# A change to a kernel

A Trainium2 kernel in raw Bass. Each change is traced through the code before it is run; then its result is given, and at the end why.

## The inputs

From the reference program:

~~~python
kernel_name = 'mk_decoder_preln_d1_seqx_r4_457c2c'
~~~

The reference program's inputs, by name, type and shape:

~~~text
x: float32 [4, 512, 512]
itok_BxS_13_99985: int32 [4, 512]
ctx_2048: float32 [4, 512, 512]
L0_attn_w_qkv: float32 [512, 6144]
L0_attn_w_gates: float32 [512, 16]
L0_attn_w_out: float32 [2048, 512]
L0_ffn_gate_w: float32 [8, 512]
L0_ffn_expert_gate: float32 [8, 352, 512]
L0_ffn_expert_up: float32 [8, 352, 512]
L0_ffn_expert_down: float32 [8, 512, 352]
L0_ffn_shared_gate: float32 [704, 512]
L0_ffn_shared_up: float32 [704, 512]
L0_ffn_shared_down: float32 [512, 704]
~~~

## The kernel

This version passes the check below. Parts that the changes do not touch are left out, as marked.

~~~python
from contextlib import ExitStack
import concourse.bass as bass
from concourse import mybir
F32 = mybir.dt.float32
F32R = mybir.dt.float32r
ALU = mybir.AluOpType
ACT = mybir.ActivationFunctionType
P = 128
BATCH, SEQ, D = 4, 512, 512
T = BATCH * SEQ
KC = D // P
TILES = T // P
TB = SEQ // P
# ... lines 14 to 17 left out
PCOLS = sum(SEQ - P * j for j in range(TB))
BLOCK = 32
POFF = {0: 0, 1: SEQ, 3: 2 * SEQ - P, 2: 2 * SEQ}
# ... lines 21 to 31 left out
SHARED = 2 * INNER
# ... lines 33 to 35 left out
SC = -(-SHARED // P)
GROUPS = HEADS // TB
U = HEADS * BATCH
CT_COLS = TOKEN_EXPERTS * KC * D
SH_COLS, SH_REST = D, SHARED - D
SH_WIDTH = 2 * D + -(-(2 * SH_REST + EXPERTS) // 64) * 64
SH_UP_COLS, SH_DOWN_COLS = KC * SH_WIDTH, SC * D
UP, DOWN = KC * 2 * INNER, IC * D
EXP_AT = CT_COLS + SH_UP_COLS + SH_DOWN_COLS
# ... lines 45 to 47 left out
def build(nc, x, token_ids, wqk_in, wv_in, wgates, wo_in, pre, out):
    with ExitStack() as ctx:
# ... lines 50 to 52 left out
        class Region:
            def __init__(self, start):
                self.at = start
            def __call__(self, name, shape, dt=F32):
# ... lines 57 to 59 left out
                if dt == F32R:
                    self.at += (OPERANDS - self.at) % OPERAND_ALIGN
                t = nc.alloc_sbuf_tensor_at(name, shape, dt, offset=self.at)
                self.at += -(-size // ALIGN) * ALIGN
# ... lines 64 to 66 left out
        bank = [ctx.enter_context(nc.psum_tensor(f"bank{i}", [P, 512], F32)) for i in range(8)]
        sb = Region(SBUF0)
        resid = sb("resid", [P, TILES, D])
        ident = sb("ident", [P, P])
        earlier = sb("earlier", [P, P])
# ... lines 72 to 83 left out
        rows_at = sb.at
        rows = sb("rows", [P, TB, D])
        xT_odd = Region(rows_at)("xT_odd", [P, 2, KC, P], F32R)
        first_region = sb.at
        store = sb("store", [P, TOKEN_EXPERTS, 2, KC, D], F32R)
        ct_hi, ct_lo = store[:, :, 0], store[:, :, 1]
        xnT = [(store[:, at, 0], store[:, at, 1]) for at in (0, 2)]
        wv = store[:, 3]
        wv_hi, wv_lo = wv[:, 0], wv[:, 1]
        sb = Region(first_region)
        x3_late = sb("x3_late", [P, PT, D])
        routing_at = sb.at
        weights_at = first_region + 4 * TILES * D
        sb = Region(weights_at)
        expert_w = sb("expert_w", [P, 2, 2 * (UP + DOWN)], F32R)
        second_region = weights_at + 4 * 2 * (UP + DOWN)
        sb = Region(second_region)
# ... lines 101 to 104 left out
        raw_at = sb.at
# ... lines 106 to 111 left out
        assert sb.at <= nc.sbuf_usable_end
        early_acts = Region(raw_at)("early_acts", [P, LATE_FROM - 1 - EARLY_FROM, SHARED])
        mid_acts = Region(weights_at)("mid_acts", [P, EARLY_FROM - FULL_STEPS, SHARED])
        sb = Region(second_region + 4 * 2 * (UP + DOWN))
        aT_hi_late = sb("aT_hi_late", [P, SC, P], F32R)
        aT_lo_late = sb("aT_lo_late", [P, SC, P], F32R)
        assert sb.at <= second_region + 4 * 2 * KC * SH_WIDTH
        sb = Region(first_region)
# ... lines 120 to 122 left out
        assert sb.at <= routing_at
        sb = Region(second_region)
# ... lines 125 to 128 left out
        class Routing:
            def __init__(self, name, at):
                self.region = sb = Region(at)
# ... lines 132 to 138 left out
        sb = by_router.region
# ... lines 140 to 160 left out
        assert sb.at <= weights_at
        def x3(t):
            return x3_early[:, t, :] if t < PT else x3_late[:, t - PT, :]
        sb = Region(second_region)
        xn = rows
        causal = sb("causal", [P, 2, P])
        gate_den = sb("gate_den", [P, TILES, HEADS])
        denom = sb("denom", [P, TB])
        factor = sb("factor", [P, 2, TB])
        wqk = sb("wqk", [P, 2, 2, KC, DH], F32R)
        wqk_hi, wqk_lo = wqk[:, :, 0], wqk[:, :, 1]
        wo = sb("wo", [P, 2, 2, D], F32R)
# ... lines 173 to 179 stand in the diff
        whole, past_first, past_second, step_first, step_second = (
            by_id.region(n, [P, TOKEN_EXPERTS]) for n in ("whole", "past_first", "past_second", "step_first", "step_second"))
        class_of = by_id.region("class_of", [P, XTILES, CLASSES - 1])
        xrows = sb("xrows", [P, TB, D])
        assert by_id.region.at <= sb.at
        probs = sb("probs", [P, PCOLS])
        p_hi = sb("p_hi", [P, PCOLS], F32R)
        p_lo = sb("p_lo", [P, PCOLS], F32R)
        assert sb.at <= raw_at
# ... lines 189 to 193 left out
        pre_at = sb.at
# ... lines 195 to 200 left out
        assert sb_pre.at <= nc.sbuf_usable_end
        zeros = sb("zeros", [P, D])
        assert sb.at <= nc.sbuf_usable_end
# ... lines 204 to 208 left out
        xs = nc.dram_tensor("xs", (XTILES * P, D), F32, kind="Internal").ap()
        xs_out = nc.dram_tensor("xs_out", (XTILES * P, D), F32, kind="Internal").ap()
        x3_rows = nc.dram_tensor("x3_rows", (T + P, D), F32, kind="Internal").ap()
        names = """x_tile0 x_tile1 x_tile2 x_tile3 x_loaded const_ready ln_eps ln_rstd xn_ready xr_ready x3_ready xnT_ready xnT_hi_done xnT_lo_done
        wg_loaded wg_hi_done wg_split gateT_ready gateT_copied gate_ready gate_sum gate_exp wv_first0 wv_first1 wv_first2 wv_first3
        wqk_loaded wv_loaded wo_loaded wqk_hi_done wv_hi_done wo_hi_done wqk_split wv_split wv_split_dve wo_split
        wqk_stored wv_stored wo_stored wq_cached wk_cached wv_cached wo_cached0 wo_cached1
# ... lines 216 to 222 stand in the diff
        logits_read minus_max exp_router
        up_loaded down_loaded
        """ + " ".join(f"{ph}_{n}" for ph in "xse" for n in ("xT_ready", "xT_hi", "xT_lo", "up", "silu", "act", "aT_ready", "aT_hi", "aT_lo", "y", "y_out"))
        names += " " + " ".join(f"{n}{j}" for n in ("x_row", "e_row", "x_y_stored") for j in range(2))
        S = {n: sem(n) for n in names.split()}
        scat = [S[f"scat{i}"] for i in range(TB)]
        gath = [S[f"gath{i}"] for i in range(PT)]
        XT, AT, YB, X_LAST = 4, 5, 7, 6
        NSUMS = SEQ // BLOCK * (P // BLOCK) * TB
        sums = bank[6][:, 0:NSUMS].rearrange("p (c a j) -> p c a j", a=P // BLOCK, j=TB)
        totals = bank[6][0:BLOCK, NSUMS:NSUMS + SEQ // BLOCK]
# ... lines 234 to 236 left out
        SH_BANKS = ((0, SH_COLS), (SH_COLS, SH_COLS), (2 * SH_COLS, 2 * SH_REST + EXPERTS))
# ... lines 238 to 254 left out
            first, end = -(-start // 4), stop // 4
            for g in range(start, 4 * first):
                step(g // 4, g % 4)
            with engine.Fori(first, end) as i:
                for j in range(4):
                    step(i, j)
            for g in range(4 * end, stop):
                step(g // 4, g % 4)
# ... lines 263 to 268 stand in the diff
        FIRST_GROUPS = ((0, 2), (2, 3), (3, 4))
        FIRST_V = (0, 1, 5, 7)
        WARM = 24
        LN_LAST = 2 * BATCH + len(FIRST_GROUPS) - 1
        WG_LO = 32
        LN_X, LN_IN = 2, 5
        XN_TURN = LN_IN + 5
        def v_tile(u):
# ... lines 277 to 281 left out
        LAST_PARTS = ((0, SEQ), (SEQ, SEQ), (2 * SEQ, 2 * P))
# ... lines 283 to 296 left out
        def triple(out_ap, a_hi, a_lo, b_hi, b_lo, first, last):
            nc.tensor.matmul(out_ap, a_hi, b_hi, start=first, stop=False)
            nc.tensor.matmul(out_ap, a_hi, b_lo, start=False, stop=False)
            return nc.tensor.matmul(out_ap, a_lo, b_hi, start=False, stop=last)
# ... lines 301 to 347 left out
        def _(sp):
# ... lines 349 to 387 left out
            def fill(rows_of, done, at, tiles):
                sp.dma_start(rows_of.rearrange("(t p) d -> p t d", p=P)[:, at:at + tiles, :],
# ... lines 390 to 396 left out
            fills = [(xs, "zero_filled_x", at) for at in range(0, XTILES, ZTILES)]
            sp.wait_ge(S["zeros_ready"], 1)
            for u in range(U):
# ... lines 400 to 447 left out
                if 2 <= u < 2 + len(fills):
                    rows_of, done, at = fills[u - 2]
                    fill(rows_of, done, at, min(ZTILES, rows_of.shape[0] // P - at))
# ... lines 451 to 502 left out
            def load_expert(e):
                at = EXP_AT + e * (UP + DOWN)
# ... lines 505 to 508 left out
                for part, used, lo, n in (("up", "e_xT_ready", 0, UP), ("down", "e_aT_ready", UP, DOWN)):
# ... lines 510 to 513 left out
                    sp.dma_start(plain(expert_w[:, e % 2, 2 * lo:2 * lo + 2 * n].rearrange("p (l n) -> p l n", l=2)),
                                 pre_parts[:, :, at + lo:at + lo + n]).then_inc(S[f"{part}_loaded"], 16)
# ... lines 516 to 532 left out
            sp.dma_start(ov[:, late, :], resid[:, late, :]).then_inc(S["stored"], 16)
            for n in range(LATE_AT):
# ... lines 535 to 541 left out
                sp.dma_start(ov[:, PLACES[n], :], resid[:, PLACES[n], :]).then_inc(S["stored"], 16)
# ... lines 543 to 552 left out
        def _(pool):
# ... lines 554 to 596 left out
            def mask(u):
                pool.wait_ge(S["exp_done"], u + 1)
                for diagonal in (probs[:, 0:2 * SEQ].rearrange("p (a c) -> p a c", a=2)[:, :, 0:P],
                                 probs[:, POFF[3]:POFF[3] + 2 * P].rearrange("p (a c) -> p a c", a=2)):
                    nc.gpsimd.tensor_tensor(diagonal, diagonal, causal[:, :, :], ALU.mult).then_inc(S["masked"], 1)
# ... lines 602 to 605 left out
            for u in range(U):
                b, h = divmod(u, HEADS)
                if u:
                    mask(u - 1)
                    pool.wait_ge(S["p_lo_done"], u)
# ... lines 611 to 632 left out
            nc.gpsimd.tensor_tensor(probs[:, 0:P], probs[:, 0:P], causal[:, 0, :], ALU.mult).then_inc(S["masked"], 1)
# ... lines 634 to 636 left out
            pool.wait_ge(S["y_added"], U * TB)
            for i in range(TB):
                pool.wait_ge(scat[i], 16 * BATCH)
            pieces = [(to[:, k:k + n, :], part, first + k * to.shape[2]) for to, part, first, n in (
                (sh_up_hi, 0, CT_COLS, 1), (sh_up_lo, 1, CT_COLS, 1),
                (sh_down_hi, 0, CT_COLS + SH_UP_COLS, SC // 2), (sh_down_lo, 1, CT_COLS + SH_UP_COLS, SC // 2)) for k in range(0, to.shape[1], n)]
            pool.wait_ge(S["pre_stored"], 16 * PRE_JOBS)
            for n, (to, part, first) in enumerate(pieces):
                pool.wait_ge(S["x_xT_ready"], n + 7)
                flat = plain(to.rearrange("p k n -> p (k n)"))
                half = flat.shape[1] // 2
                for at in (0, half):
                    nc.gpsimd.dma_start(flat[:, at:at + half], pre_parts[:, part, first + at:first + at + half]).then_inc(S["sh_loaded"], 16)
# ... lines 650 to 681 left out
            def add_rows(g):
# ... lines 683 to 685 left out
                nc.gpsimd.indirect_dma_start(out, bass.IndirectOffsetOnAxis(ids_e[:, g:g + 1], 0), x3_early[:, g % E_ROWS, :], None, compute_op=ALU.add).then_inc(S["e_added"], 16)
# ... lines 687 to 692 left out
            pool.wait_ge(S["stored"], 16 * (LATE_AT + 1))
# ... lines 694 to 698 left out
        def _(act):
# ... lines 700 to 740 left out
                nc.scalar.activation(gateT[:, :], bank[3][:, :], ACT.Copy).then_inc(S["gateT_copied"], 1)
            def gate_exp(b):
                act.wait_ge(S["gate_sum"], 2 * b + 2)
                of = gate_den[:, TB * b:TB * b + TB, :]
                nc.scalar.activation(of, of, ACT.Exp, scale=-1.0).then_inc(S["gate_exp"], 1)
            def softmax_part(u):
                if u:
# ... lines 748 to 754 stand in the diff
            def softmax_last():
                u = U - 1
                act.wait_ge(S["p_lo_done"], u)
# ... lines 758 to 763 stand in the diff
            def o_part(u):
                act.wait_ge(S["pv_ready"], u + 1)
                if u >= 2:
                    act.wait_ge(S["y_ready"], TB * (u - 1))
                nc.scalar.activation(o_hi[:, u % 2, :], bank[5][:, :], ACT.Copy).then_inc(S["o_hi_done"], 1)
            high_v(0, 0)
            high_v(0, 1)
# ... lines 771 to 784 left out
            for u in range(U):
# ... lines 786 to 791 left out
                if u:
                    act.wait_ge(S["s_ready"], u)
                nc.scalar.activation(q_hi[:, :], bank[0][:, :], ACT.Copy).then_inc(S["qk_hi_done"], 1)
# ... lines 795 to 797 left out
                nc.scalar.activation(k_hi[:, :], bank[1][:, :], ACT.Copy).then_inc(S["qk_hi_done"], 1)
# ... lines 799 to 832 left out
            def aT_high_last():
                act.wait_ge(S["x_aT_ready"], XTILES)
                for n, (c0, c1) in enumerate(LAST_PARTS_X):
# ... lines 836 to 942 left out
        def _(dve):
            steps = [0]
            def link(instruction):
                steps[0] += 1
                instruction.then_inc(S["step"], 1)
                dve.wait_ge(S["step"], steps[0])
            def ln_stats(n, t):
                link(nc.vector.bn_stats(stats[:, t % TB, :], resid[:, t, :]))
            def ln_eps(n, tiles=range(TB), lo=0, hi=TB):
# ... lines 952 to 954 left out
                nc.vector.tensor_scalar(vareps[:, lo:hi], meanvar[:, lo:hi, 1], EPS, None, ALU.add).then_inc(S["ln_eps"], 1)
# ... lines 956 to 960 left out
            def turn(tile, to=bank[XT]):
                return nc.vector.transpose(to[:, :], tile.rearrange("p (a y k) -> p k a y", a=QUADS, y=BLOCK))
            def count(w, prefix, prefix_done):
# ... lines 964 to 968 left out
                link(nc.vector.tensor_tensor_scan(running[:, 0:n], restart[:, 0:n], prefix[:, n:2 * n], 0.0, ALU.mult, ALU.add))
                link(nc.vector.tensor_tensor(ahead[:, 0:n], running[:, 0:n], prefix[:, n:2 * n], ALU.subtract))
                nc.vector.tensor_tensor(ahead[:, 0:n], ahead[:, 0:n], prefix[:, 0:n], ALU.add).then_inc(prefix_done, 1)
            def route_ends(w):
# ... lines 973 to 978 left out
                link(nc.vector.tensor_reduce(full[:, 0:experts], by(above), mybir.AxisListType.X, ALU.add))
                link(nc.vector.tensor_scalar(full[:, :], full[:, :], 1.0, None, ALU.max))
                link(nc.vector.tensor_tensor_scan(upto[:, 0:experts], ones[:, 0:experts], full[:, 0:experts], 0.0, ALU.mult, ALU.add))
                link(nc.vector.tensor_tensor(base[:, 0:experts], upto[:, 0:experts], full[:, 0:experts], ALU.subtract))
                link(nc.vector.tensor_scalar(base[:, 0:experts], base[:, 0:experts], float(P), None, ALU.mult))
            def route_slots(w, prefix_done, c):
                by = lambda a: a[:, 0:NE].rearrange("p (e t) -> p e t", e=EXPERTS)
                if c == 0:
                    dve.wait_ge(prefix_done, 1)
                    link(nc.vector.tensor_tensor(by(w.places), by(w.ahead), w.base[:, 0:EXPERTS].unsqueeze(2).to_broadcast([P, EXPERTS, TILES]), ALU.add))
                link(nc.vector.tensor_tensor(w.above[:, 0:NE], w.places[:, 0:NE], choice[c][:, 0:NE], ALU.mult))
                link(nc.vector.tensor_reduce(w.slot_f[:, :], w.above[:, 0:NE].rearrange("p (e t) -> p t e", e=EXPERTS), mybir.AxisListType.X, ALU.add))
                link(nc.vector.tensor_copy(slot_e[:, c, :], w.slot_f[:, :]))
            def route_tiles(w, tiles, tile_expert):
# ... lines 993 to 996 left out
                link(nc.vector.tensor_reduce(w.tile_f[:, 0:tiles], owners, mybir.AxisListType.X, ALU.add))
# ... lines 998 to 1010 left out
            def classes_x():
# ... lines 1012 to 1017 left out
                link(nc.vector.tensor_reduce(w.full[:, 0:E4], by(w.above), mybir.AxisListType.X, ALU.add))
                link(nc.vector.tensor_scalar(places, places, float(P - 1), None, ALU.add))
                link(nc.vector.tensor_tensor(by(w.above), per_expert(by(w.running)[:, :, TILES - TB - 1]), each(places), ALU.is_gt))
                link(nc.vector.tensor_reduce(class_len[:, 0:E4], by(w.above), mybir.AxisListType.X, ALU.add))
# ... lines 1022 to 1024 left out
            def class_places():
                E4 = TOKEN_EXPERTS
                link(nc.vector.tensor_tensor_scan(class_end[:, :], ones[:, 0:CLASSES], class_len[:, :], 0.0, ALU.mult, ALU.add))
# ... lines 1028 to 1030 left out
                link(nc.vector.tensor_scalar(past_second[:, :], past_first[:, :], float(P), None, ALU.add))
# ... lines 1032 to 1035 left out
            def slots_x():
# ... lines 1037 to 1040 left out
                link(nc.vector.tensor_tensor(by(w.places), by(w.ahead), per_expert(class_base[:, 0:E4]), ALU.add))
                for past, more in ((past_first, step_first), (past_second, step_second)):
                    link(nc.vector.tensor_tensor(by(w.above), by(w.ahead), per_expert(past[:, :]), ALU.is_ge))
                    link(nc.vector.tensor_tensor(by(w.above), by(w.above), per_expert(more[:, :]), ALU.mult))
                    link(nc.vector.tensor_tensor(w.places[:, 0:n], w.places[:, 0:n], w.above[:, 0:n], ALU.add))
                link(nc.vector.tensor_tensor(w.above[:, 0:n], w.places[:, 0:n], w.chosen[:, 0:n], ALU.mult))
                link(nc.vector.tensor_reduce(w.slot_f[:, :], w.above[:, 0:n].rearrange("p (e t) -> p t e", e=E4), mybir.AxisListType.X, ALU.add))
                link(nc.vector.tensor_copy(slot_x[:, :], w.slot_f[:, :]))
            def tiles_x():
# ... lines 1050 to 1052 left out
                link(nc.vector.tensor_reduce(tile_f, class_of[:, :, :], mybir.AxisListType.X, ALU.add))
                for k in (1, 2):
                    link(nc.vector.tensor_scalar(class_of[:, :, 0], class_of[:, :, k * TOKEN_EXPERTS - 1], float(-TOKEN_EXPERTS), None, ALU.mult))
                    link(nc.vector.tensor_tensor(tile_f, tile_f, class_of[:, :, 0], ALU.add))
                nc.vector.tensor_copy(expert_x[:, :], tile_f).then_inc(S["route_x_done"], 1)
            def route_x(u):
# ... lines 1059 to 1061 left out
                elif u == 2:
                    dve.wait_ge(S["prefix_read"], 1)
                    classes_x()
                elif u == 3:
                    class_places()
                elif u == 4:
                    slots_x()
                elif u == 5:
                    tiles_x()
            def turn_xn(t, to, u):
                dve.wait_ge(S["tanh_done"], 3 * u - 2)
                dve.wait_ge(S[f"xn_turned{t % TB // 2}"], 32 * QUADS * (t // TB))
                turn(xn[:, t % TB, :], bank[to]).then_inc(S["xnT_ready"], 1)
# ... lines 1075 to 1079 left out
            def v_low(n, of):
# ... lines 1081 to 1083 left out
                nc.vector.tensor_tensor(lo, bank[of][:, :], hi.bitcast(F32), ALU.subtract).then_inc(S["v_lo_done"], 1)
# ... lines 1085 to 1087 left out
            def y_add(u, i, of=7):
                dve.wait_ge(S["y_ready"], TB * u + i + 1)
                dve.wait_ge(S["factor_done"], u + 1)
                row = resid[:, TB * (u // HEADS) + i, :]
                nc.vector.scalar_tensor_tensor(out=row, in0=bank[of][:, :], scalar=factor[:, u % 2, i:i + 1], in1=row,
                                               op0=ALU.mult, op1=ALU.add).then_inc(S["y_added"], 1)
            def p_part(u):
                if u:
                    dve.wait_ge(S["pv_ready"], u)
                dve.wait_ge(S["masked"], 2 * u + 2)
                link(nc.vector.tensor_copy(p_hi[:, :], probs[:, :]))
                nc.vector.tensor_tensor(p_lo[:, :], probs[:, :], p_hi[:, :].bitcast(F32), ALU.subtract).then_inc(S["p_lo_done"], 1)
            def p_last():
                u = U - 1
                dve.wait_ge(S["pv_ready"], u)
                for i, (lo, n) in enumerate(LAST_PARTS):
                    for j in ((), (1, 3), (2,))[i]:
                        dve.wait_ge(S["exp_done"], u + 1 + i)
                        diagonal = probs[:, POFF[j]:POFF[j] + P]
                        nc.vector.tensor_tensor(diagonal, diagonal, causal[:, 0, :], ALU.mult).then_inc(S["masked"], 1)
                    dve.wait_ge(S["masked"], 2 * u + (1, 3, 4)[i])
                    link(nc.vector.tensor_copy(p_hi[:, lo:lo + n], probs[:, lo:lo + n]))
                    nc.vector.tensor_tensor(p_lo[:, lo:lo + n], probs[:, lo:lo + n], p_hi[:, lo:lo + n].bitcast(F32), ALU.subtract).then_inc(S["p_lo_done"], 1)
# ... lines 1111 to 1128 stand in the diff
                    last = nc.vector.tensor_tensor(denom[rows_of, :], totals.rearrange("p (t a) -> p t a", a=P // BLOCK)[:, :, a], gate_den[rows_of, TB * b:TB * b + TB, h], ALU.mult)
                link(last)
                nc.vector.reciprocal(factor[:, u % 2, :], denom[:, :]).then_inc(S["factor_done"], 1)
            def gate_add(b):
                dve.wait_ge(S["gate_ready"], b + 1)
                of = gate_den[:, TB * b:TB * b + TB, :]
                turned = bank[4][:, :].rearrange("p (t h) -> p t h", t=TB)
                nc.vector.tensor_copy(of, turned[:, :, 0:HEADS]).then_inc(S["gate_sum"], 1)
                dve.wait_ge(S["gate_sum"], 2 * b + 1)
                nc.vector.tensor_tensor(of, turned[:, :, WG_LO:WG_LO + HEADS], of, ALU.add).then_inc(S["gate_sum"], 1)
            def gate_plus(b):
                dve.wait_ge(S["gate_exp"], b + 1)
                of = gate_den[:, TB * b:TB * b + TB, :]
                link(nc.vector.tensor_scalar(of, of, 1.0, None, ALU.add))
# ... lines 1143 to 1159 left out
            first_eps(1)
            low_v(0, 2)
            ln_apply(1, 2, xn[:, 2, :], "xn_ready")
            first_stats(3)
            first_eps(2)
            xnT_low(2, FIRST_BANKS[2])
            ln_apply(2, 3, xn[:, 3, :], "xn_ready")
            v_low(0, FIRST_V[0])
# ... lines 1168 to 1174 stand in the diff
            for u in range(U):
                b, h = divmod(u, HEADS)
                if xnT_slot(u) is not None:
                    turn_xn(xnT_slot(u), 2, u)
                lo_part(q_lo[:, :], bank[0][:, :], q_hi[:, :], "qk_hi_done", "q_lo_done", 2 * u + 1)
                if u >= 2:
                    y_add(u - 2, 0)
                if u:
# ... lines 1183 to 1187 left out
                lo_part(k_lo[:, :], bank[1][:, :], k_hi[:, :], "qk_hi_done", "k_lo_done", 2 * u + 2)
# ... lines 1189 to 1208 left out
                        dve.wait_ge(S["x_loaded"], 16 * (BATCH - 1))
                    for i in range(2 * (h - LN_IN), 2 * (h - LN_IN) + 2):
                        ln_stats(ln, TB * (b + 1) + i)
                    if h == LN_IN + 1:
                        ln_eps(ln)
                        ln += 1
                if u:
                    o_low(u - 1)
# ... lines 1217 to 1223 stand in the diff
                if b and LN_X + 2 <= h < LN_X + 4:
                    for i in range(2 * (h - LN_X - 2), 2 * (h - LN_X - 2) + 2):
                        if b > 1:
                            dve.wait_ge(scat[i], 16 * (b - 1))
                        ln_apply(ln - 1, TB * (b - 1) + i, xrows[:, i, :], "xr_ready")
                if b + 1 < BATCH and LN_IN + 2 <= h < LN_IN + 4:
                    for i in range(2 * (h - LN_IN - 2), 2 * (h - LN_IN - 2) + 2):
                        dve.wait_ge(S["xnT_ready"], TB * b + i + 1)
# ... lines 1232 to 1235 left out
            def ln_stats_x(first, end):
                dve.wait_ge(S["y_added"], TB * U)
# ... lines 1238 to 1259 left out
            def shared_add(n):
# ... lines 1261 to 1264 left out
                nc.vector.tensor_tensor(row, bank[y_bank(n)][:, :], row, ALU.add).then_inc(S["s_y_out"], 1)
            def step(ph, g, j=0, first=False, last=False, between=None):
# ... lines 1267 to 1278 left out
                if between:
                    between()
# ... lines 1281 to 1284 left out
                for n, (c0, c1) in enumerate(parts):
# ... lines 1286 to 1290 left out
            def add_x(t):
                dve.wait_ge(gath[t % PT], 16 * (t // PT) + 16)
                row = resid[:, t, :]
                nc.vector.tensor_tensor(row, row, x3(t), ALU.add).then_inc(S["x_added"], 1)
            def stats_3(t):
                dve.wait_ge(S["x_added"], t + 1)
                ln_stats(0, t)
                for k, group in enumerate(LN_GROUPS):
# ... lines 1299 to 1308 left out
            y_factors(U - 2)
# ... lines 1310 to 1315 left out
            step("x", 0, first=True, between=lambda: sum_keys(U - 1))
            y_factors(U - 1)
            y_add(U - 1, 0, TAIL_BANKS[1][0])
            step("x", 1, between=last_y)
# ... lines 1320 to 1336 left out
            step("x", XTILES - 1, last=True, between=lambda: apply_3(0))
# ... lines 1338 to 1367 left out
            def below_max(t0, t1):
                dve.wait_ge(S["logits_read"], t1)
                part = by_tile(logits, t0, t1)
                link(nc.vector.tensor_reduce(row_max[:, t0:t1], part, mybir.AxisListType.X, ALU.max))
                nc.vector.tensor_tensor(part, part, over(row_max[:, t0:t1], t1 - t0), ALU.subtract).then_inc(S["minus_max"], 1)
            def find_best(n, t0, t1):
                dve.wait_ge(S["exp_router"], n)
                part = by_tile(logits, t0, t1)
                link(nc.vector.tensor_reduce(row_sum[:, t0:t1], part, mybir.AxisListType.X, ALU.add))
# ... lines 1377 to 1384 left out
            def choose(t0, t1):
                of = slice(t0, t1)
                link(nc.vector.tensor_copy(best_f[:, of, :], best_at[:, of, 0:TOPK]))
                link(nc.vector.tensor_tensor(row_sum[:, of], best[:, of, 0], best[:, of, 1], ALU.add))
                link(nc.vector.tensor_scalar(row_sum[:, of], row_sum[:, of], 1e-20, None, ALU.add))
# ... lines 1390 to 1412 left out
            def read_table():
# ... lines 1414 to 1416 left out
                link(nc.vector.scalar_tensor_tensor(out=ids_f[:, 1, :], in0=table[:, 0:ETILES], scalar=-1.0, in1=ids_f[:, 0, :], op0=ALU.add, op1=ALU.add))
                nc.vector.tensor_copy(ids_e[:, :], ids_f[:, 1, :]).then_inc(S["ids_ready"], 1)
                link(nc.vector.tensor_copy(weights_e[:, :], table[:, ETABLE:ETABLE + ETILES]))
                link(nc.vector.tensor_tensor(weights_e[:, :], table[:, 2 * ETABLE:2 * ETABLE + ETILES], weights_e[:, :], ALU.add))
            def tables():
# ... lines 1422 to 1424 left out
                link(nc.vector.tensor_scalar(loads_e[:, :], w.tile_f[:, :], 16.0, 16.0, ALU.mult, ALU.add))
                owners, tile_f = w.tile_of[:, :, :], w.tile_f
                link(nc.vector.tensor_reduce(tile_f[:, :], owners[:, :, 0::2], mybir.AxisListType.X, ALU.add))
                link(nc.vector.tensor_reduce(odd_f[:, :], owners[:, :, 1::2], mybir.AxisListType.X, ALU.add))
                nc.vector.tensor_tensor(place_e[:, :], tile_f[:, :], odd_f[:, :], ALU.subtract).then_inc(S["route_e_done"], 1)
            dve.wait_ge(S["zeros_ready"], 3)
            for g in range(TILES):
# ... lines 1432 to 1434 left out
                elif g == 1:
# ... lines 1436 to 1438 left out
                elif g == 2:
                    take_x(9, 10, 11)
                elif g == 3:
                    apply_3(3)
                    take_x(12, 13)
                elif g == 4:
                    take_x(14, 15)
                elif g == 5:
                    apply_3(4)
                elif g == FIRST_ROUTED:
                    below_max(0, FIRST_ROUTED)
                elif g == FIRST_ROUTED + 1:
                    find_best(1, 0, FIRST_ROUTED)
                elif g == TILES - 2:
# ... lines 1453 to 1458 left out
            nc.vector.tensor_tensor(by_router.chosen[:, :], choice[0][:, :], choice[1][:, :], ALU.add).then_inc(S["chosen_ready"], 1)
# ... lines 1460 to 1495 left out
            step("e", ETILES - 1, last=True, between=lambda: aT_low_s(LATE_AT))
# ... lines 1497 to 1501 left out
        def _(pe):
            def count_ahead(chosen, to, n):
                pe.wait_ge(S["chosen_ready"], n)
                nc.tensor.matmul(to[:, 0:NE], earlier[:, :], chosen[:, :], start=True, stop=True)
                nc.tensor.matmul(to[:, NE:2 * NE], ones[:, :], chosen[:, :], start=True, stop=True).then_inc(S["prefix_ready"], 1)
            def transpose_xn(t, to):
                pe.wait_ge(S["xn_ready"], t + 1)
                for k in range(KC):
                    last = nc.tensor.transpose(bank[to][:, k * P:k * P + P], every(xn[:, t % TB, :], k), ident[:, :])
# ... lines 1511 to 1522 left out
            def project(c, b, to, ready):
                hi, lo = xnT[b % 2]
                for k in range(KC):
                    last = triple(to[:, :], wqk_hi[:, c, k, :], wqk_lo[:, c, k, :], hi[:, k, :], lo[:, k, :], k == 0, k == KC - 1)
                last.then_inc(S[ready], 1)
            def v_product(n, to, between=None):
                g, t = divmod(n, TB)
                hi, lo = (a[:, :, t * P:t * P + P] for a in xnT[g // GROUPS % 2])
                for k in range(KC):
                    if k == KC // 2 and between:
                        between()
                    last = triple(to[:, :], hi[:, k, :], lo[:, k, :], wv_hi[:, k, :], wv_lo[:, k, :], k == 0, k == KC - 1)
                last.then_inc(S["vt_ready"], 1)
            def first_v_products(between):
                hi, lo = xnT[0]
                for k in range(KC):
# ... lines 1539 to 1542 left out
                    if k == KC - 1:
                        between()
                    for n in range(2):
# ... lines 1546 to 1548 left out
                        last = triple(bank[FIRST_V[n]][:, :], hi[:, k, of], lo[:, k, of], wv_hi[:, k, :], wv_lo[:, k, :], k == 0, k == KC - 1)
                        if k == KC - 1:
                            last.then_inc(S["vt_ready"], 1)
            def warm_up():
                for _ in range(WARM):
                    nc.tensor.transpose(bank[FIRST_V[-1]][:, 0:P], ident[:, :], ident[:, :])
            def scores(u):
                pe.wait_ge(S["q_lo_done"], u + 1)
                pe.wait_ge(S["k_lo_done"], u + 1)
# ... lines 1558 to 1565 stand in the diff
                    if v < HEADS:
                        pe.wait_ge(S["wqk_split"], 2 * v + c + 1)
                    else:
                        pe.wait_ge(S["wk_cached" if c else "wq_cached"], 16 * (v - HEADS + 1))
                elif part == "wv":
                    if v < GROUPS:
                        pe.wait_ge(S["wv_split"], KC * (v + 1) - 1)
                    else:
                        pe.wait_ge(S["wv_cached"], 16 * (v - GROUPS + 1))
                elif v < HEADS:
# ... lines 1576 to 1578 left out
            def values(u, parts=1):
                pe.wait_ge(S["p_lo_done"], u + 1)
                pe.wait_ge(S["v_lo_done"], TB * (u // TB) + TB)
                if u:
                    pe.wait_ge(S["o_lo_done"], u)
                g, c = divmod(u, TB)
                hi, lo = (a[:, :, c * DH:c * DH + DH] for a in v_of[g % 2])
                for j in range(TB):
                    n = SEQ - P * j
                    if parts > 1 and j:
                        pe.wait_ge(S["p_lo_done"], u + (1, 2, 3, 3)[j])
                    last = triple(bank[5][:, P * j:], hi[:, j, :], lo[:, j, :],
                                  p_hi[:, POFF[j]:POFF[j] + n], p_lo[:, POFF[j]:POFF[j] + n], j == 0, j == TB - 1)
                last.then_inc(S["pv_ready"], 1)
            def output(u, i, to=7):
                pe.wait_ge(S["o_lo_done"], u + 1)
                weights_ready("wo", u)
                triple(bank[to][:, :], o_hi[:, u % 2, i * P:i * P + P], o_lo[:, u % 2, i * P:i * P + P], wo_hi[:, u % 2, :], wo_lo[:, u % 2, :], True, True).then_inc(S["y_ready"], 1)
            def output_in_turn(u, i):
                if u == 0 and i == 0:
                    pe.wait_ge(S["prefix_read"], 1)
                if TB * u + i:
                    pe.wait_ge(S["y_added"], TB * u + i)
# ... lines 1602 to 1613 left out
            for u in range(U):
# ... lines 1615 to 1617 left out
                pe.wait_ge(S["v_lo_done"], v_before(u))
                if u:
                    pe.wait_ge(S["q_lo_done"], u)
                if h == 0:
                    pe.wait_ge(S["xnT_lo_done"], TB * b + TB)
                if u and third_bank(u - 3) == 0:
                    pe.wait_ge(S["y_added"], TB * (u - 3) + 3)
                project(0, b, bank[0], "q_ready")
                if u >= 2:
                    output_in_turn(u - 2, 0)
                if u == 0:
                    transpose_gates(0)
                weights_ready("wqk", u, 1)
                if u:
                    pe.wait_ge(S["k_lo_done"], u)
                project(1, b, bank[1], "k_ready")
                if u >= 2:
                    output_in_turn(u - 2, 1)
                if u == 0:
                    count_ahead(by_id.chosen, bank[7], 1)
                t = xnT_slot(u)
                if gates_slot(u):
                    pe.wait_ge(S["tanh_done"], 3 * u)
                    pe.wait_ge(S["xnT_lo_done"], TB * (b + 1) + TB)
                    gates(gates_slot(u))
                n = v_tile(u)
                if n is not None:
                    weights_ready("wv", n // TB)
                    pe.wait_ge(S["xnT_lo_done"], TB * (n // TB // GROUPS) + n % TB + 1)
                    pe.wait_ge(S["q_lo_done"], u + 1)
# ... lines 1648 to 1652 left out
                if n is None and u >= 2:
                    pe.wait_ge(S["q_lo_done"], u + 1)
# ... lines 1655 to 1666 left out
                if n is None and u >= 2:
                    pe.wait_ge(S["y_added"], TB * (u - 2) + 2)
                    output(u - 2, 3)
            pe.wait_ge(S["q_lo_done"], U)
            pe.wait_ge(S["k_lo_done"], U)
            pe.wait_ge(S["y_added"], TB * (U - 3) + 3)
# ... lines 1673 to 1681 left out
            def up(ph, g, products, first, between=None, to=0):
# ... lines 1683 to 1685 left out
                for j, (hi, lo) in enumerate(products):
                    if j and between:
                        between()
                    for k in range(KC):
                        last = triple(bank[to + j][:, 0:WIDTH[ph]], xT_hi[:, k, :], xT_lo[:, k, :], hi(k), lo(k), k == 0, k == KC - 1)
                last.then_inc(S[f"{ph}_up"], 1)
            def down(ph, g, hi, lo, second, between=None, to=YB, parts=None):
# ... lines 1693 to 1695 left out
                for c in range(NCH[ph]):
                    w = chunk(ph, c)[1]
                    if c == NCH[ph] - 1 and between:
                        between()
                    for n, (c0, _) in enumerate(parts):
                        if c == c0:
                            pe.wait_ge(S[f"{ph}_aT_lo"], len(aT_parts(ph)) * g + n + 1)
                    last = triple(bank[to][:, :], aT_hi[0:w, c, :], aT_lo[0:w, c, :], hi(c, w), lo(c, w), c == 0, c == NCH[ph] - 1)
# ... lines 1704 to 1727 left out
            def x_step(i, j, last=False, second=True, rows_next=0):
# ... lines 1729 to 1733 left out
                if not second:
                    pe.wait_ge(S["y_added"], TB * (U - 1) + 1)
# ... lines 1736 to 1740 left out
            values(U - 1, len(LAST_PARTS))
            pe.wait_ge(S["ct_loaded"], 16 * TOKEN_EXPERTS)
            pe.wait_ge(S["y_added"], TB * (U - 2))
            up("x", 0, [matrix(0)], True, to=X_FIRST)
            transpose_rows_x(1)
            for i in range(TB - 1):
                pe.wait_ge(S["y_added"], TB * (U - 2) + TAIL_BANKS[1][i] + 1)
# ... lines 1748 to 1754 left out
            down("x", XTILES - 1, *matrix(XTILES - 1), False, to=X_LAST, parts=LAST_PARTS_X)
            pe.wait_ge(S["sh_loaded"], 16 * SH_PIECES)
            def up_s(g, between=None):
                pe.wait_ge(S["s_xT_lo"], g + 1)
                hi, lo = xT_of(g)
                for j in range(3):
                    if g and j != 1:
                        pe.wait_ge(S["s_act"], 2 * g - 1 + j // 2)
                    at, n = SH_BANKS[j]
                    of = slice(at, at + n)
                    for k in range(KC):
                        last = triple(bank[j][:, 0:n], hi[:, k, :], lo[:, k, :], sh_up_hi[:, k, of], sh_up_lo[:, k, of], k == 0, k == KC - 1)
                    if j:
                        last.then_inc(S["s_up"], 1)
                    if j == 0 and between:
                        between()
# ... lines 1771 to 1780 left out
            def down_s(n, between={}):
# ... lines 1782 to 1784 left out
                to = bank[y_bank(n)]
                for c in range(SC - 1):
                    if c in between:
                        between[c]()
                    if c in (0, KC):
                        pe.wait_ge(S["s_aT_lo"], 3 * n + 1 + c // KC)
                    triple(to[:, :], hi[:, c, :], lo[:, c, :], sh_down_hi[:, c, :], sh_down_lo[:, c, :], c == 0, False)
                pe.wait_ge(S["s_aT_lo"], 3 * n + 3)
                if SC - 1 in between:
                    between[SC - 1]()
                nc.tensor.matmul(to[:, :], hi[:, SC - 1, :], sh_down_hi[:, SC - 1, :], start=False, stop=False)
                nc.tensor.matmul(to[:, :], hi[:, SC - 1, :], sh_down_lo[:, SC - 1, :], start=False, stop=True).then_inc(S["s_y"], 1)
# ... lines 1797 to 1804 left out
            def e_up(g, p, first=False, between=None):
                products = [[lambda k, at=part + c * INNER: expert_w[:, bass.ds(p, 1), at + 2 * INNER * k:at + 2 * INNER * k + INNER].rearrange("p a n -> p (a n)")
                             for part in (0, UP)] for c in range(2)]
                up("e", g, products, first, between)
            def e_down(g, p, second, between=None):
                down("e", g, *[lambda c, w, at=part: expert_w[0:w, bass.ds(p, 1), at + c * D:at + c * D + D].rearrange("p a n -> p (a n)")
                               for part in (2 * UP, 2 * UP + DOWN)], second, between)
# ... lines 1812 to 1843 left out
            for n in range(FULL_STEPS, LATE_AT):
                if n == FULL_STEPS + 2:
                    count_ahead(by_router.chosen, bank[3], 2)
                between = {2: lambda: transpose_act_s(n + 1)}
                if n == LATE_AT - 3:
                    between[4] = slot_table
                if n == LATE_AT - 1:
                    between = {2: first_rows_e, SC - 2: first_up_e}
                down_s(n, between)
# ... lines 1853 to 1860 left out
            at = place(last - 1)
            e_up(last, place(last))
            transpose_act_s(LATE_AT)
            e_down(last - 1, at, True)
            at = place(last)
            transpose_act("e", last)
            down_s(LATE_AT, {KC: lambda: transpose_act_s(LATE_AT + 1)})
            e_down(last, at, True)
            down_s(LATE_AT + 1, {KC: lambda: transpose_act_s(LATE_AT + 2)})
            down_s(LATE_AT + 2)
def kernel(x, itok_BxS_13_99985, ctx_2048, L0_attn_w_qkv, L0_attn_w_gates, L0_attn_w_out, L0_ffn_gate_w, L0_ffn_expert_gate, L0_ffn_expert_up, L0_ffn_expert_down, L0_ffn_shared_gate, L0_ffn_shared_up, L0_ffn_shared_down):
# ... lines 1872 to 1882 left out
    halves = [m[of] for of in (slice(0, SH_COLS), slice(SH_COLS, SHARED)) for m in (f(L0_ffn_shared_gate), f(L0_ffn_shared_up))] + [f(L0_ffn_gate_w)]
    sh_up = np.zeros((D, SH_WIDTH), np.float32)
    sh_up[:, :2 * SHARED + EXPERTS] = np.concatenate(halves, 0).T
# ... lines 1886 to 1904 left out
    return r.results[0]["out"][:T].reshape(BATCH, SEQ, D)
~~~

## The check

Each version is built for the chip and then run in the instruction-level simulator with its race detector on. The run must end, and the outputs must be finite and agree with the reference within bounds. A version can fail by a data race, a semaphore race, a deadlock, NaN or inf, wrong values, a read of memory that it has not written, or a refusal by the build. The simulator fills memory that was never written with NaN and refuses most reads of bytes that still belong to an earlier tile.

## Change 1, to the kernel above

~~~diff
--- before.py
+++ after.py
@@ -173,7 +173,9 @@
         wo_hi, wo_lo = wo[:, :, 0], wo[:, :, 1]
         o_hi = sb("o_hi", [P, 2, SEQ], F32R)
         o_lo = sb("o_lo", [P, 2, SEQ], F32R)
-        q_hi, q_lo, k_hi, k_lo = (sb(n, [P, SEQ], F32R) for n in ("q_hi", "q_lo", "k_hi", "k_lo"))
+        q = sb("q", [P, 2, SEQ], F32R)
+        q_hi, q_lo = q[:, 0, :], q[:, 1, :]
+        k_hi, k_lo = (sb(n, [P, SEQ], F32R) for n in ("k_hi", "k_lo"))
         by_id = Routing("by_id", sb.at)
         ids_ge = by_id.region("ids_ge", [P, TOKEN_EXPERTS + 1, TILES])
         class_len, class_end, class_base = (by_id.region(f"class_{n}", [P, CLASSES]) for n in ("len", "end", "base"))
@@ -216,7 +218,7 @@
         pre_loaded pre_hi pre_lo pre_stored
         q_ready k_ready vt_ready s_ready pv_ready y_ready
         qk_hi_done v_hi_done o_hi_done tanh_done exp_done
-        q_lo_done k_lo_done v_lo_done p_lo_done o_lo_done sums_zeroed keys_summed factor_done y_added masked stored
+        q_lo_done k_lo_done v_lo_done p_lo_done o_lo_done keys_summed last_scores_added factor_done y_added masked stored
         ids_loaded zeros_ready zero_filled_x spare_filled step prefix_ready prefix_read prefix_e_read chosen_ready route_x_done route_e_done
         ct_loaded sh_loaded late_loaded0 late_loaded1 late_loaded2 late_stored
         scat0 scat1 scat2 scat3 gath0 gath1 gath2 gath3 gath4 gath5 gath6 gath7 x_added table_ready ids_ready xn_stored0 xn_stored1 xn_turned0 xn_turned1 x3_stored0 x3_stored1 x3_turned0 x3_turned1 e_added sh_zeroed
@@ -263,6 +265,7 @@
         TURNED_FROM = 4
         TAIL_BANKS = ((0, 1, 2, 3), (1, 2, 3, 1))
         X_FIRST, LAST_AT = 7, 3
+        HALVES_BANK, HALVES_AT = 4, 2 * P
         def third_bank(u):
             return 7 if u + 2 <= U - TB else 0
         FIRST_BANKS = (2, 3, 4, 6)
@@ -748,7 +751,10 @@
                     act.wait_ge(S["p_lo_done"], u)
                     act.wait_ge(S["keys_summed"], u)
                 act.wait_ge(S["s_ready"], u + 1)
-                for i, (lo, n) in enumerate(((0, SEQ), (SEQ, SEQ), (2 * SEQ, 2 * P))):
+                for i in (0, 2, 1):
+                    lo, n = LAST_PARTS[i]
+                    if i == 1:
+                        act.wait_ge(S["last_scores_added"], u + 1)
                     nc.scalar.activation(probs[:, lo:lo + n], bank[2 + i][:, 0:n], ACT.Tanh, scale=SCALE / SOFTCAP).then_inc(S["tanh_done"], 1)
                 act.wait_ge(S["tanh_done"], 3 * u + 3)
                 nc.scalar.activation(probs[:, :], probs[:, :], ACT.Exp, scale=SOFTCAP).then_inc(S["exp_done"], 1)
@@ -758,6 +764,8 @@
                 act.wait_ge(S["keys_summed"], u)
                 act.wait_ge(S["s_ready"], u + 1)
                 for i, (lo, n) in enumerate(LAST_PARTS):
+                    if i == 1:
+                        act.wait_ge(S["last_scores_added"], u + 1)
                     nc.scalar.activation(probs[:, lo:lo + n], bank[2 + i][:, 0:n], ACT.Tanh, scale=SCALE / SOFTCAP).then_inc(S["tanh_done"], 1)
                     act.wait_ge(S["tanh_done"], 3 * u + i + 1)
                     nc.scalar.activation(probs[:, lo:lo + n], probs[:, lo:lo + n], ACT.Exp, scale=SOFTCAP).then_inc(S["exp_done"], 1)
@@ -1111,18 +1119,23 @@
             def o_low(u):
                 lo_part(o_lo[:, u % 2, :], bank[5][:, :], o_hi[:, u % 2, :], "o_hi_done", "o_lo_done", u + 1)
             def sum_keys(u):
-                if u == 0:
-                    dve.wait_ge(S["sums_zeroed"], 1)
                 for j in range(TB):
                     cols = probs[:, POFF[j]:POFF[j] + SEQ - P * j].rearrange("p (c k) -> p c k", k=BLOCK)
                     last = nc.vector.tensor_reduce(sums[:, j * P // BLOCK:, 0, j], cols, mybir.AxisListType.X, ALU.add, apply_transpose=True)
                 last.then_inc(S["keys_summed"], 1)
-            def y_factors(u):
+            def add_last_scores(u):
+                dve.wait_ge(S["s_ready"], u + 1)
+                at = POFF[TB - 1] % SEQ
+                halves = bank[HALVES_BANK][:, HALVES_AT:HALVES_AT + 2 * P].rearrange("p (a n) -> p n a", a=2)
+                nc.vector.tensor_reduce(bank[2 + POFF[TB - 1] // SEQ][:, at:at + P], halves, mybir.AxisListType.X, ALU.add).then_inc(S["last_scores_added"], 1)
+            def y_factors(u, between=None):
                 b, h = divmod(u, HEADS)
                 dve.wait_ge(S["keys_summed"], u + 1)
                 for a in range(1, P // BLOCK):
                     last = nc.vector.tensor_copy(sums[0:BLOCK, :, a, :], sums[a * BLOCK:a * BLOCK + BLOCK, :, 0, :])
                 link(last)
+                if between:
+                    between()
                 link(nc.vector.tensor_reduce(totals, sums[0:BLOCK, :, :, :].rearrange("p c a j -> p c (a j)"), mybir.AxisListType.X, ALU.add))
                 for a in range(P // BLOCK):
                     rows_of = slice(a * BLOCK, a * BLOCK + BLOCK)
@@ -1168,7 +1181,7 @@
             v_low(1, FIRST_V[1])
             xnT_low(3, FIRST_BANKS[3])
             dve.wait_ge(S["xnT_lo_done"], TB)
-            nc.vector.memset(sums[:, :, 0, :], 0.0).then_inc(S["sums_zeroed"], 1)
+            link(nc.vector.memset(sums[:, :, 0, :], 0.0))
             for n in range(2, TB):
                 v_low(n, FIRST_V[n])
             ln = len(FIRST_GROUPS)
@@ -1217,7 +1230,9 @@
                 if u >= 2 and v_tile(u) is not None:
                     y_add(u - 2, 3)
                 if 0 < u < U - 1:
-                    y_factors(u - 1)
+                    y_factors(u - 1, lambda: add_last_scores(u))
+                else:
+                    add_last_scores(u)
                 if u >= 2 and v_tile(u) is None:
                     y_add(u - 2, 3)
                 route_x(u)
@@ -1558,8 +1573,14 @@
                 if u:
                     pe.wait_ge(S["tanh_done"], 3 * u)
                 for j in (0, 1, 3, 2):
-                    to = bank[2 + POFF[j] // SEQ][:, POFF[j] % SEQ:POFF[j] % SEQ + SEQ - P * j]
-                    last = triple(to, k_hi[:, j * P:j * P + P], k_lo[:, j * P:j * P + P], q_hi[:, j * P:], q_lo[:, j * P:], True, True)
+                    hi, lo = k_hi[:, j * P:j * P + P], k_lo[:, j * P:j * P + P]
+                    if j == TB - 1:
+                        halves = bank[HALVES_BANK][:, HALVES_AT:HALVES_AT + 2 * P].rearrange("p (a n) -> p a n", a=2)
+                        nc.tensor.matmul(halves, hi, q[:, :, j * P:], start=True, stop=False)
+                        nc.tensor.matmul(halves[:, 0, :], lo, q_hi[:, j * P:], start=False, stop=True)
+                    else:
+                        to = bank[2 + POFF[j] // SEQ][:, POFF[j] % SEQ:POFF[j] % SEQ + SEQ - P * j]
+                        last = triple(to, hi, lo, q_hi[:, j * P:], q_lo[:, j * P:], True, True)
                 last.then_inc(S["s_ready"], 1)
             def weights_ready(part, v, c=0):
                 if part == "wqk":
~~~

### Trace

1. The diff in order.
 - Allocation: `q_hi`/`q_lo` become the two planes of one tensor `q` [P, 2, SEQ] F32R. `k_hi`/`k_lo` keep their form.
 - Semaphores: `sums_zeroed` goes, `last_scores_added` comes.
 - Constants: `HALVES_BANK, HALVES_AT = 4, 256`.
 - `softmax_part`: tanh parts run 0, 2, 1, with a new wait before part 1.
 - `softmax_last`: the same wait before part 1, order unchanged.
 - DVE: `sum_keys` loses a wait; `add_last_scores` is new; `y_factors` gains a callback.
 - Memset of `sums`: linked through `step`.
 - Trip tail: `add_last_scores(u)` runs in every trip.
 - PE `scores`: the j=3 product goes to bank 4 as two halves.

2. Allocation. One plane is 512*4 = 2048 bytes. The old pair occupied 4096 bytes when each start was aligned, and `q` occupies 4096. `q_hi = q[:, 0, :]` is still sliced as `q_hi[:, :]` by ACT and `q_lo[:, :]` by DVE. The matmul operand `q[:, :, 384:]` is [128, 2, 128], partition from dim 0, inner step 1. It has 256 columns, under 512. Its writers are the ACT copy of bank 0 and the DVE subtract. `scores` waits on `q_lo_done >= u+1`, and the subtract itself follows `qk_hi_done`, so both planes are written.

3. Arithmetic of j=3. The first matmul has `start=True` and writes hi·q_hi to bank 4 columns 256..383 and hi·q_lo to 384..511. The second, `start=False`, adds lo·q_hi to 256..383. The sum over `a` is hi·q_hi + lo·q_hi + hi·q_lo, exactly the three products of `triple`. Could j=2, issued next into bank 4 with `start=True`, spoil it? Its output is columns 0..255. The Trainium skill (PSUM) says `first_mm` clears bits over the whole bank but not data, and nothing accumulates onto the halves afterwards. The halves survive. Of the j=3 matmuls, none with `stop=True` writes the upper half; the same page says `last_mm` has no observable effect on hardware.

4. Destination. `POFF[3]` = 1024 - 128 = 896. `at` = 384, bank 2 + 1 = 3, columns 384..511. ACT part 1 reads bank 3 columns 0..511: j=1 fills 0..383, the reduction fills 384..511. No column is unwritten. The view `"p (a n) -> p n a"` puts `a` innermost, so `AxisListType.X` gives [P, 128] from [P, 128, 2]. It is fp32 from PSUM to PSUM on DVE, one tensor input, a 4-byte output. That is legal.

5. Does `s_ready` cover j=3, whose matmuls carry no increment? The order is (0, 1, 3, 2), so `last` comes from j=2. The skill's TensorE page states that matmuls start and complete in program order, so the increment follows the halves. This closes.

6. Reuse of bank 4 by the next trip. `scores(u+1)` waits `tanh_done >= 3u+3`. In `softmax_part` the third tanh of trip u is part 1, which waited `last_scores_added >= u+1`; that increment is on the reduction reading the halves. At u=0 there is no earlier halves read. At u=1, tanh_done 3 implies last_scores_added 1. For the last head, the second tanh is part 1, so 3U also implies it. PE cannot overwrite unread halves here. The reduction's write to bank 3 is behind `s_ready >= u+1`, and `scores(u)` waited `tanh_done >= 3u`, so the older read of bank 3 is finished.

7. Partial counts of `tanh_done`. `turn_xn` in trip u waits `3*u - 2`, the first tanh of trip u-1, and writes bank 2. Part 0 is still first, so bank 2 is released. `gates` waits 3u, all three. `softmax_last` keeps order 0, 1, 2, and `p_last` counts on `exp_done` in that order. The counts keep their meaning where printed.

8. Gates use all of bank 4: `turned` spans four 128-column groups, read by `gate_add`. Could the halves meet them? The old j=2 output already overlapped columns 0..255 of that layout, and `scores` has no wait inside its j loop, so protection of bank 4 stands ahead of j=3 as much as of j=2. For later batches, PE writes before `scores` follow `tanh_done >= 3*u`, hence the reduction of u-1. The placement of later gate transposes is left out.

9. `sums_zeroed`. The memset now increments `step` and DVE waits on it at once. `sum_keys(0)` runs later on the same queue, so its wait was redundant. `link` increments and waits from the one counter, so no count shifts. `y_factors` calls the callback after `link(last)`, between two linked instructions; the reduction touches banks 3 and 4, while the neighbours touch bank 6. No hazard within DVE.

10. Call coverage. u=0 takes `else`; u=1..U-2 go through `y_factors`; u=U-1 takes `else`. Each trip increments once, U in all, matching ACT's `u + 1`. Later `y_factors(U-2)` and `y_factors(U-1)` pass no callback.

11. Deadlock. ACT part 1 of trip u now needs DVE to reach the tail of trip u. Before that DVE runs `o_low(u-1)`, needing `o_hi_done` from `o_part(u-1)`. If ACT ran `softmax_part(u)` before `o_part(u-1)`, there would be a cycle. ACT's body there is left out. `pv_ready` for u-1 needs only `p_lo_done` and older state, not the softmax of u, so the printed lines contain no cycle. This remains open.

12. Concurrent reads. After `s_ready`, ACT part 2 reads bank 4 columns 0..255 while DVE reads bank 4 columns 256..511, and no semaphore separates them. The skill's PSUM page says ScalarE and VectorE reading one bank and quadrant together collide on silicon, reads included. In the check a data race concerns conflicting accesses; two reads of disjoint bytes change nothing, and whether the detector counts such a pair as a bank conflict is not printed. This is the strongest doubt.

13. Weighing. Values, counts, bounds and PE reuse close. Two doubts remain: the read pair of step 12, which would show as a race, and the hidden ACT order of step 11, which would hang. The riskiest new access, PE's overwrite of the halves, is closed by `act.wait_ge(S["last_scores_added"], u + 1)` before the tanh that PE counts. The forecast is a pass, with a bank conflict as the chief alternative.

Verdict before the run: it passes the check (chance of passing: 69 in 100).

### Result

The version failed with a data race.

~~~text
PsumBankConflict: PSUM bank conflict (core 0): Activation READ(bank4) and the earlier DVE READ(bank4) both use PSUM bank 4, partitions 0-31, and nothing orders them: the earlier instruction is DVE instruction #38 and engine Activation is only synchronized with DVE instructions through #37.
Prior Instruction I-4790 : DVE TensorReduce wait:S[s_ready]>=1 out=[dt.float32@bank3_set+384:[[512, 128], [1, 128]]] in=[dt.float32@bank4_set+256:[[512, 128], [1, 128], [128, 2]]] op=AluOpType.add axis=AxisListType.X  update:S[last_scores_added]++1
Current Instruction I-2392 : ACT Activation out=[dt.float32@probs_157_set+1024:[[1280, 128], [1, 256]]] in=[dt.float32@bank4_set:[[512, 128], [1, 256]], 0, 0.0017677669529663688, 0] func=ActivationFunctionType.Tanh  update:S[tanh_done]++1
~~~

## Trying a fix

Step 12 names this pair: DVE instruction #38, I-4790, against Activation I-2392, both reading bank 4. ACT is synchronized only through #37. The `last_scores_added` wait must precede the bank 4 tanh; part order 0, 1, 2 supplies that, as `softmax_last` already does.

~~~diff
--- before.py
+++ after.py
@@ -752,5 +752,5 @@
                     act.wait_ge(S["keys_summed"], u)
                 act.wait_ge(S["s_ready"], u + 1)
-                for i in (0, 2, 1):
+                for i in range(len(LAST_PARTS)):
                     lo, n = LAST_PARTS[i]
                     if i == 1:
~~~

Part 0 reads bank 2 only; part 1 then waits for `last_scores_added`, and part 2 follows it on the same queue, so both bank 4 reads are ordered. Each tanh count again frees the banks it freed before the change, and 3u still implies the reduction. No count or space changes. The hidden ACT order of step 11 could still hang in trip 1, and a later bank conflict could have been hidden. Chance of passing: 85 in 100.

The patched version passed the check.

The run confirms that, with part order 0, 1, 2, nothing it checks remains unordered and the ACT order left out does not hang; the patched version was not run on a chip. The patch cures the fault. It gives up the change's early tanh of part 2, so that tanh can no longer overlap the reduction. Keeping order 0, 2, 1 and moving the wait to `if i == 2:` would also order the reads, but no run tested that.

## Why change 1 failed

The rule comes from the message and the PSUM page: two engines on one bank and quadrant need an order, even for two reads of disjoint columns. Before the change j=3 went straight to bank 3, so ACT alone read the scores, between `s_ready` and `tanh_done`.

A chip would be harmed if the reads overlap in time: the page measured ScalarE-read with VectorE-read collisions raising `PSUM_COLLISION`, with wrong data mostly returned. That timing in this kernel is not run.

The trace in hindsight. Step 12 went wrong. It found the exact pair and cited the right page, then wrote that "two reads of disjoint bytes change nothing", against that page's "reads against reads included". It was right that the check does not print "whether the detector counts such a pair as a bank conflict", but the page's rule already made the unordered pair a fault. An unordered pair met in the first trip was thus weighed as a doubt, and step 13 forecast a pass and called PE's overwrite of the halves the riskiest new access, which it was not.

Step 12 is also too wide: in `softmax_last` the wait before i=1 precedes i=2, so the last head is ordered.

For bank 4, step 6 asked only when PE may overwrite it and never listed its simultaneous readers. Step 11's feared cycle is not there: the patched version keeps ACT's wait on `last_scores_added` in every trip, and it ends.

To carry over. When a change adds an access by one engine to a PSUM bank that another engine reads or writes, pair every access of the two engines by bank and quadrant, reads included, and find the semaphore that orders each pair; disjoint columns do not excuse it.
